# A change to a kernel

A Trainium2 kernel in raw Bass. Each change is traced through the code before it is run; then its result is given, and at the end why.

## The inputs

From the reference program:

~~~python
kernel_name = 'mk_decoder_preln_d1_seqx_r8_c416c8'
~~~

The reference program's inputs, by name, type and shape:

~~~text
x: float32 [64, 64, 128]
ctx_1024: float32 [64, 64, 128]
mask_BxSxS2_if1: int32 [64, 64, 64]
L0_attn_wq: float32 [128, 128]
L0_attn_bq: float32 [128]
L0_attn_wk: float32 [128, 128]
L0_attn_bk: float32 [128]
L0_attn_wv: float32 [128, 128]
L0_attn_bv: float32 [128]
L0_attn_wo: float32 [128, 128]
L0_attn_bo: float32 [128]
L0_xattn_qw: float32 [128, 128]
L0_xattn_qb: float32 [128]
L0_xattn_kw: float32 [128, 128]
L0_xattn_kb: float32 [128]
L0_xattn_vw: float32 [128, 128]
L0_xattn_vb: float32 [128]
L0_xattn_ow: float32 [128, 128]
L0_xattn_ob: float32 [128]
L0_ffn_centroids: float32 [8, 128]
L0_ffn_ln_g: float32 [8, 128]
L0_ffn_ln_b: float32 [8, 128]
L0_ffn_w1: float32 [8, 512, 128]
L0_ffn_b1: float32 [8, 512]
L0_ffn_w2: float32 [8, 128, 512]
L0_ffn_b2: float32 [8, 128]
~~~

## The kernel

This version passes the check below. Parts that the changes do not touch are left out, as marked.

~~~python
import concourse.bass as bass
from concourse import mybir
from contextlib import ExitStack
B, S, D, H = 64, 64, 128, 16
HD = D // H
E, F = 8, 512
P = 128
T = B * S
NT = T // P
CHUNK = 512
UNITS = CHUNK // P
SEQS = CHUNK // S
NCH = T // CHUNK
# ... lines 14 to 24 left out
CAP = T + P
SPARE = FT - NT
PADS = (E + SPARE) * P
WCOLS = F + F + FC + D
PH = 4
ITERS = NCH // 2
# ... lines 31 to 38 left out
def decoder_layer(nc, x, tok_ids, pad_ids, ctx_in, mask_q, mask_k, wts, bias_cols, bv_cols, bo_rows, consts, centro, ln_g, ln_b,
                  w1t, w2t, b1c, b2, out):
    f32, f16, bf16, i32 = mybir.dt.float32, mybir.dt.float16, mybir.dt.bfloat16, mybir.dt.int32
    ALU, ACT, AX = mybir.AluOpType, mybir.ActivationFunctionType, mybir.AxisListType
    es = ExitStack()
    with es:
# ... lines 45 to 48 left out
        xs_dram = nc.dram_tensor("sorted_in", (E * CAP + SPARE * P, D + 1), f32, kind="Internal").ap()
        ys_dram = nc.dram_tensor("results", (T + PADS, D), f32, kind="Internal").ap()
# ... lines 51 to 63 left out
        bor = sb("bor", [1, 2, D])
        bo_eff = sb("bo_eff", [P, 2, D])
# ... lines 66 to 71 left out
        xin = [sb(f"xin{i}", [P, UNITS, D]) for i in range(2)]
        cin = [sb(f"cin{i}", [P, UNITS, D]) for i in range(2)]
        x1 = [sb(f"x1_{i}", [P, UNITS, D]) for i in range(2)]
        xb = [sb(f"xb{i}", [P, UNITS, D]) for i in range(2)]
# ... lines 76 to 81 left out
        mraw = [sb(f"mraw{i}", [P, 2, UNITS, S], i32) for i in range(2)]
# ... lines 83 to 89 left out
        xn = sb("xn", [P, UNITS, D])
# ... lines 91 to 109 left out
        x2 = sb("x2", [P, NT, D])
        pads = sb("pads", [P, E + SPARE])
        toks = sb("toks", [P, NT])
        xhat = [sb(f"xhat{i}", [P, UNITS, D + 1]) for i in range(2)]
        ybuf = wpack[:, :, :].rearrange("p e c -> p (e c)")[:, 0:NT * D].rearrange("p (t d) -> p t d", d=D)
# ... lines 115 to 119 left out
        xl = late_sb(2, UNITS, D)
# ... lines 121 to 126 left out
        oh = sb("oh", [P, E, UNITS])
        inc = sb("inc", [P, E, UNITS])
        row = [sb(f"row{i}", [P, E, UNITS]) for i in range(4)]
        carry = sb("carry", [P, E])
        posf = sb("posf", [P, UNITS])
        pos = [sb(f"pos{i}", [P, UNITS], i32) for i in range(2)]
# ... lines 133 to 145 left out
        et = sb("et", [P, FT], i32)
        trow = sb("trow", [P, FT], i32)
        padrow = sb("padrow", [P, E], i32)
        padsrc = late_sb(0, E, D + 1)
        wb = [kbd_mem[i // 3][:, (i % 3) * 2 * WCOLS:(i % 3 + 1) * 2 * WCOLS].bitcast(f32) for i in range(4)] + [late_sb(2, WCOLS)]
        xt = [late_sb(0, D + 1) for i in range(RING)]
        xtT = [late_sb(1, P) for i in range(2)]
        hT = [late_sb(i, FC, P) for i in range(2)]
        yt = [late_sb(2, D + 1) for i in range(RING)]
# ... lines 155 to 163 left out
        spare, ln_own, ln_stats, rstd_own, rstd_ok = sem("spare"), sem("ln_own"), sem("ln_stats"), sem("rstd_own"), sem("rstd_ok")
        xn_ok, xb_ok = sem("xn_ok"), sem("xb_ok")
        p_mm, p_read = sem("p_mm"), [sem("p_read0"), sem("p_read1")]
        rope_ok, hi_ok, lo_ok = sem("rope_ok"), sem("hi_ok"), sem("lo_ok")
        kbd_ok = sem("kbd_ok")
        a_mm, mx_ok, b_mm, exp_ok, pv_mm = sem("a_mm"), sem("mx_ok"), sem("b_mm"), sem("exp_ok"), sem("pv_mm")
        rden_ok, on_ok, ot_mm, ot_ok, wo_mm, res_ok = (sem("rden_ok"), sem("on_ok"), sem("ot_mm"), sem("ot_ok"),
                                                       sem("wo_mm"), sem("res_ok"))
        b1_mm, b1_ok = sem("b1_mm"), sem("b1_ok")
        mv3_own, mv3_ok, r_own, r_ok = sem("mv3_own"), sem("mv3_ok"), sem("r_own"), sem("r_ok")
        xl_ok = sem("xl_ok")
        xhat_ok, base_ok = sem("xhat_ok"), sem("base_ok")
        table, route, amax_ok, sig_ok, oh_ok, rank_mm, rank_ok, et_ok = (sem("table"), sem("route"), sem("amax_ok"), sem("sig_ok"), sem("oh_ok"),
                                                                  sem("rank_mm"), sem("rank_ok"), sem("et_ok"))
        scattered, scaled = [sem("scattered0"), sem("scattered1")], sem("scaled")
        route2, pads_ok, pad_out, tok_ok, pos_seen = sem("route2"), sem("pads_ok"), sem("pad_out"), sem("tok_ok"), sem("pos_seen")
        wb_in = [sem(f"wb_in{r}") for r in range(RING)]
        xt_in = [sem(f"xt_in{r}") for r in range(RING)]
        yt_out = [sem(f"yt_out{r}") for r in range(RING)]
        xtT_mm, xtT_ok, h_mm, relu_act, relu_dve, y_mm, y_ok = (sem("xtT_mm"), sem("xtT_ok"), sem("h_mm"), sem("relu_act"),
                                                                sem("relu_dve"), sem("y_mm"), sem("y_ok"))
        yg_in = [sem(f"yg_in{c}") for c in range(NT // 4)]
        pad_in, yt_taken = sem("pad_in"), sem("yt_taken")
        out_ok, out_done = sem("out_ok"), sem("out_done")
        B1_COL = H * (HD + 1)
        wflat = wpack[:, :, :].rearrange("p e c -> p (e c)")
# ... lines 190 to 197 stand in the diff
        CROSS_ITEMS = [n for step in STEPS_CROSS for part in step for n in part]
        def items(k):
            return SELF_ITEMS if k % PH < 2 else CROSS_ITEMS
        def step_items(k, u, when):
            return (STEPS_SELF if k % PH < 2 else STEPS_CROSS)[u][when]
        BODY_USES = 2 * len(SELF_ITEMS) + 2 * len(CROSS_ITEMS)
        def pad_experts(engine, e0, e1):
            for e in range(e0, e1):
                first = engine.value_load(padrow[0:1, e:e + 1], min_val=e * CAP, max_val=e * CAP + T)
# ... lines 207 to 213 stand in the diff
        def place(k, item):
            return sum(len(items(j)) for j in range(k)) + items(k).index(item)
        def pbank(k, item):
            return place(k, item) % 2
        def written(it, k, item):
            return it * BODY_USES + (place(k, item) + 1)
        def earlier_read(it, k, item):
            return it * (BODY_USES // 2) + place(k, item) // 2
        def read_out(it, k, item):
            return it * (BODY_USES // 2) + (place(k, item) // 2 + 1)
        block = es.enter_context(nc.Block())
        @block.sync
        def _(sp):
            def load_x(row, k):
                sp.dma_start(xin[k % 2][:, :, :],
                             x[bass.ds(row, CHUNK), :].rearrange("(u p) d -> p u d", p=P)).then_inc(x_in[k % 2], 16)
            def load_ctx(row, k):
                sp.dma_start(cin[k % 2][:, :, :],
                             ctx_in[bass.ds(row, CHUNK), :].rearrange("(u p) d -> p u d", p=P)).then_inc(c_in[k % 2], 16)
            def load_masks(row, k):
                for side, m in enumerate((mask_q, mask_k)):
                    sp.dma_start(mraw[k % 2][:, side, :, :],
                                 m[bass.ds(row, CHUNK), :].rearrange("(u p) s -> p u s", p=P)).then_inc(m_in[k % 2], 16)
            sp.dma_start(cst[:, :], consts).then_inc(w_in, 16)
            load_x(0 * CHUNK, 0)
# ... lines 239 to 252 left out
            for e in range(E):
                sp.dma_start(wpack[:, e, F:2 * F].rearrange("p (c d) -> p c d", c=FC),
                             w2t[e, :, :].rearrange("(c p) d -> p c d", p=P)).then_inc(ffw_in, 16)
                sp.dma_start(wpack[:, e, 2 * F + FC:WCOLS], b2[e:e + 1, :].to_broadcast([P, D])).then_inc(ffw_in, 16)
            with sp.Fori(0, ITERS - 1) as it:
                for k in range(2):
                    row = ((it + 1) * 2 + k) * CHUNK
                    sp.wait_ge(xn_ok, it * PH + (k + 3))
                    load_x(row, k)
                    sp.wait_ge(p_mm, written(it, k + 2, "C"))
                    load_ctx(row, k + 2)
                    sp.wait_ge(madd_ok, it * 2 + (k + 1))
                    load_masks(row, k + 2)
# ... lines 266 to 272 left out
            def load_tile(tile, r):
                expert = sp.value_load(et[0:1, bass.ds(tile, 1)], min_val=0, max_val=E - 1)
                col = sp.snap(expert * WCOLS)
                sp.dma_start(wb[r][:, :], wflat[:, bass.ds(col, WCOLS)]).then_inc(wb_in[r], 16)
# ... lines 277 to 297 left out
        def _(pe):
            def item(it, k, name):
                if name in "LAR":
                    if k > PH - 1:
                        {"L": transpose_rows, "A": affinity, "R": ranks}[name](it, k - 1)
                    else:
                        pe.wait_ge(p_read[pbank(k, name)], earlier_read(it, k, name))
                        pe.sem_inc(p_read[pbank(k, name)], 1)
# ... lines 306 to 308 left out
                par, bk = k % 2, bankP[pbank(k, name)]
                if place(k, name) > 1 or k > 0:
                    pe.wait_ge(p_read[pbank(k, name)], earlier_read(it, k, name))
                self_attn = k % PH < 2
                src = xnT if self_attn else cxT
                if name == "T":
# ... lines 315 to 321 left out
                elif name[0] == "S":
                    part, g = "KQ".index(name[1]), int(name[2])
# ... lines 324 to 328 left out
                elif name in ("V0", "V1"):
                    for j in range(4):
                        seq = 4 * int(name[1]) + j
                        last = nc.tensor.matmul(bk[:, j * D:(j + 1) * D], src[:, seq, :, :].rearrange("p a s -> p (a s)"),
                                                w[:, WV if self_attn else XV, :], start=True, stop=True)
                else:
                    for n in {"K": ("T",) if self_attn else ("C",), "Q": () if self_attn else ("T",)}.get(name, ()):
                        pe.wait_ge(p_read[pbank(k, n)], read_out(it, k, n))
                    wi = {"Q": WQ, "Qr": WQR, "K": WK, "Kr": WKR}[name] if self_attn else {"Q": XQ, "K": XK}[name]
                    last = nc.tensor.matmul(bk[:, :].rearrange("p (b s) -> p b s", b=SEQS), w[:, wi, :], (xnT if name[0] == "Q" else src)[:, :, 0, :], start=True, stop=True)
                last.then_inc(p_mm, 1)
            UB = PH * UNITS
            def bank_for(it, k, name):
                kk, nm = finish_place(it, k, name)
                pe.wait_ge(p_read[pbank(kk, nm)], earlier_read(it, kk, nm))
                return bankP[pbank(kk, nm)]
            def transpose_rows(it, k):
                bk = bank_for(it, k, "L")
# ... lines 347 to 350 left out
            def affinity(it, k):
                bk = bank_for(it, k, "A")
                kl, nl = finish_place(it, k, "L")
                pe.wait_ge(p_read[pbank(kl, nl)], read_out(it, kl, nl))
# ... lines 355 to 357 left out
            def ranks(it, k):
                bk = bank_for(it, k, "R")
                pe.wait_ge(oh_ok, finished(it, k))
                ohf = oh[:, :, :].rearrange("p e t -> p (e t)")
                nc.tensor.matmul(bk[:, 0:E * UNITS], tri, ohf, start=True, stop=True)
                nc.tensor.matmul(bk[:, E * UNITS:2 * E * UNITS], ones[:, :], ohf, start=True, stop=True).then_inc(p_mm, 1)
            def scores(it, k, u):
# ... lines 365 to 369 left out
                if u == 0:
                    for name in ("SQ2", "SQ3"):
                        pe.wait_ge(p_read[pbank(k, name)], read_out(it, k, name))
                for h in range(2):
# ... lines 374 to 376 left out
                    if cross:
                        nc.tensor.matmul(bankA[h][:, :], idb[:, :], madd[par][:, 0, u, :].unsqueeze(1).broadcast_to([P, 8, S]),
# ... lines 379 to 387 left out
            def scores_t(it, k, u, b):
# ... lines 389 to 393 left out
                for pr in range(PAIRS):
                    for t in range(2):
                        nc.tensor.matmul(bankB[b][t * S:(t + 1) * S, pr * S:(pr + 1) * S],
                                         mx[u % 2][:, 2 * pr + t:2 * pr + t + 1].broadcast_to([P, S]),
# ... lines 398 to 402 left out
                if k % PH > 1:
                    last = nc.tensor.matmul(bankB[b][:, :], dupid[b][:, :, :].rearrange("p a s -> p (a s)"),
                                            madd[par][:, 1, u, :].unsqueeze(1).broadcast_to([P, PAIRS, S]),
                                            start=False, stop=True, skip_group_check=True)
                last.then_inc(b_mm, 1)
            def attend(it, k, u):
                par = k % 2
                if u % 2 == 0:
                    name = "V1" if u else "V0"
                    pe.wait_ge(p_read[pbank(k, name)], read_out(it, k, name))
# ... lines 413 to 431 left out
                    for c in range(FC):
                        last = nc.tensor.matmul(bankO[:, B1_COL + e * FC + c:B1_COL + e * FC + c + 1],
                                                w1raw[:, e, c * P:(c + 1) * P], lnb[:, e:e + 1], start=True, stop=True)
                last.then_inc(b1_mm, 1)
            pe.sem_inc(pv_mm, PV0)
            for s in (ot_mm, b_mm, h_mm):
                pe.sem_inc(s, START)
            pe.sem_inc(y_mm, Y0)
            pe.wait_ge(w_in, 80)
            pe.wait_ge(setup_dve, 8)
            for a in range(2):
                nc.tensor.matmul(bankY[:, a * P:(a + 1) * P], bvc[:, a:a + 1].broadcast_to([P, P]), w[:, WO if a == 0 else XO, :],
                                 start=True, stop=False)
                last = nc.tensor.matmul(bankY[:, a * P:(a + 1) * P], ones[0:1, :], bor[0:1, a, :], start=False, stop=True)
            last.then_inc(bo_mm, 1)
            for name in items(0)[:-1]:
                item(0, 0, name)
            scores(0, 0, 0)
            pe.wait_ge(bo_done, 1)
            hidden_bias(0, E // 2)
            def phase(it, k, last=False):
                for u in range(UNITS):
                    ahead = not last
                    scores_t(it, k, u, 0)
                    if k or u:
                        out_transpose(it, *((k, u - 1) if u else (k - 1, UNITS - 1)))
# ... lines 458 to 464 stand in the diff
                    if ahead or u < UNITS - 1:
# ... lines 466 to 475 stand in the diff
                    for name in step_items(k + 1, u, 2) if ahead else ():
                        item(it, k + 1, name)
            phase(0, 0)
            with pe.Fori(0, ITERS - 1) as it:
                for k in range(1, PH + 1):
                    phase(it, k)
            for k in range(1, PH):
                phase(ITERS - 1, k, k == PH - 1)
            out_transpose(ITERS - 1, PH - 1, UNITS - 1)
            out_project(ITERS - 1, PH - 1, UNITS - 1)
            transpose_rows(ITERS - 1, PH)
            affinity(ITERS - 1, PH)
            ranks(ITERS - 1, PH)
            pe.wait_ge(on_ok, NT * 2 + START)
            hidden_bias(E // 2, E)
            pe.wait_ge(b1_ok, 1)
            def up_t(i, j):
                pe.wait_ge(xt_in[j % RING], i * (FU // RING * 16) + (j // RING + 1) * 16)
                pe.wait_ge(xtT_ok, i * FU + (j - 1 + XT0))
                nc.tensor.transpose(bankA[j % 2][:, 0:P], xt[j % RING][:, 0:D], ident).then_inc(xtT_mm, 1)
            def up(i, j):
                pe.wait_ge(xtT_ok, i * FU + (j + 1 + XT0))
                pe.wait_ge(wb_in[j % RING], i * (FU // RING * 16) + (j // RING + 1) * 16)
                pe.wait_ge(relu_act, i * FU + (j - 1 + RELU0))
                pe.wait_ge(relu_dve, i * FU + (j - 1 + Y0))
                for c in range(FC):
# ... lines 502 to 505 left out
            def down(i, j):
# ... lines 507 to 510 left out
                for c in range(FC):
                    last = nc.tensor.matmul(dst[:, 0:D], hT[j % 2][:, c, :], wb[j % RING][:, F + c * P:F + (c + 1) * P],
# ... lines 513 to 528 left out
        def _(act):
# ... lines 530 to 535 left out
            def copy_rows(it, k, name, dst):
                act.wait_ge(p_mm, written(it, k, name))
                nc.scalar.activation(dst[:, :, :, :], bankP[pbank(k, name)][:, :].rearrange("p (b s) -> p b s", b=SEQS)
                                     .unsqueeze(2).broadcast_to([P, SEQS, 2, S]), ACT.Copy).then_inc(p_read[pbank(k, name)], 1)
            def high(it, k, part):
# ... lines 541 to 544 left out
                else:
                    bk = bankP[pbank(k, name)]
# ... lines 547 to 550 left out
                    nc.scalar.activation(p32[part][:, :], bk[:, :], ACT.Identity, bias=bias).then_inc(p_read[pbank(k, name)], 1)
            def values(it, k, name):
                bk, j = bankP[pbank(k, name)], int(name[1])
# ... lines 554 to 560 left out
                ins.then_inc(p_read[pbank(k, name)], 1)
            def stack(it, k, name):
                bk, g = bankP[pbank(k, name)], int(name[2])
                act.wait_ge(p_mm, written(it, k, name))
                nc.scalar.activation((ks if name[1] == "K" else qs[k % 2])[:, g, :], bk[0:STK, :], ACT.Copy)\
                    .then_inc(p_read[pbank(k, name)], 1)
            def copy_rows_t(it, k):
                kk, nm = finish_place(it, k, "L")
                act.wait_ge(p_mm, written(it, kk, nm))
                nc.scalar.activation(xlT[:, :, :].rearrange("p a d -> p (a d)"), bankP[pbank(kk, nm)][:, :], ACT.Copy)\
                    .then_inc(p_read[pbank(kk, nm)], 1)
# ... lines 572 to 575 left out
            def prepare(it, k, names):
                for name in names:
                    if name == "T":
                        copy_rows(it, k, name, xnT)
                    elif name == "C":
                        copy_rows(it, k, name, cxT)
                    elif name in ("K", "Q"):
                        high(it, k, 0 if name == "K" else 1)
                    elif name in ("SK0", "SK1", "SK2", "SK3", "SQ0", "SQ1", "SQ2", "SQ3"):
                        stack(it, k, name)
                    elif name == "L" and k > PH - 1:
                        copy_rows_t(it, k - 1)
                    elif name in ("V0", "V1"):
                        values(it, k, name)
            act.wait_ge(bo_mm, 1)
            nc.scalar.activation(bo_eff[:, :, :].rearrange("p a d -> p (a d)"), bankY[:, 0:2 * P], ACT.Copy).then_inc(bo_done, 1)
            act.wait_ge(v9_ok, 1)
            prepare(0, 0, items(0)[:-1])
            def expert_rows(it, k):
                act.wait_ge(scattered[k - 3], it * (16 * UNITS) + 16)
                for u in range(UNITS):
                    ins = nc.scalar.activation(xhat[k - 3][:, u, 0:D], xl[:, u, :], ACT.Copy, scale=r2[:, u:u + 1])
                ins.then_inc(xhat_ok, 1)
            def phase(it, k, last=False):
                for u in range(UNITS):
                    ahead = not last
                    exps(it, k, u, 0)
                    if ahead and u == 2:
                        prepare(it, k + 1, ["K"])
# ... lines 605 to 611 stand in the diff
                    if k > 2 and u == 3:
                        expert_rows(it, k)
                    if ahead:
                        prepare(it, k + 1, [n for n in step_items(k + 1, u, 2) if n != "K"])
            phase(0, 0)
            with act.Fori(0, ITERS - 1) as it:
                for k in range(1, PH + 1):
                    phase(it, k)
            for k in range(1, PH):
                phase(ITERS - 1, k, k == PH - 1)
            copy_rows_t(ITERS - 1, PH)
            expert_rows(ITERS - 1, PH)
            act.wait_ge(amax_ok, NCH)
            nc.scalar.activation(alpha[:, :], amax[:, :], ACT.Exp, scale=-1.0).then_inc(sig_ok, 1)
            act.wait_ge(pads_ok, 1)
            act.wait_ge(tok_ok, 1)
            pad_experts(act, E // 2, E)
            for par in range(2):
                act.wait_ge(scattered[par], 16 + ITERS * 16 * UNITS)
            act.wait_ge(pad_out, 16 * E)
            act.wait_ge(et_ok, 1)
            def load_rows(tile, r):
                first = act.value_load(trow[0:1, bass.ds(tile, 1)], min_val=0, max_val=E * CAP + (SPARE - 1) * P)
                act.dma_start(xt[r][:, :], xs_dram[bass.ds(first, P), :]).then_inc(xt_in[r], 16)
            def copy_tile_t(i, j):
                act.wait_ge(xtT_mm, i * FU + (j + 1))
# ... lines 638 to 662 left out
        def _(dve):
# ... lines 664 to 676 left out
            nc.vector.tensor_copy(carry[:, :], cst[:, C_REGION:C_REGION + E])
            nc.vector.tensor_scalar(negid[:, :], ident, -1.0, None, ALU.mult).then_inc(setup_dve, 1)
# ... lines 679 to 706 left out
            def norm(it, k):
                if k > 0:
                    dve.wait_ge(p_mm, written(it, k - 1, "T"))
                dve.wait_ge(rstd_ok, it * PH + (k + 1))
                for u in range(UNITS):
                    ins = nc.vector.tensor_scalar(xn[:, u, :], rows(k, u), mv[:, u, 0:1], rstd[:, u:u + 1], ALU.subtract, ALU.mult)
                ins.then_inc(xn_ok, 1)
            def rotate(it, k, name):
                part = 0 if name[0] == "K" else 1
                if name in ("K", "Q") and k > 0:
# ... lines 717 to 719 left out
                bi = {"Q": 0, "Qr": 1, "K": 2, "Kr": 3}[name]
                col = C_SIN if rot else C_COS
                nc.vector.scalar_tensor_tensor(
                    (t_sin if rot else p32)[part][:, :].rearrange("p (b s) -> p b s", b=SEQS),
                    bankP[pbank(k, name)][:, :].rearrange("p (b s) -> p b s", b=SEQS), bcol[:, bi:bi + 1],
                    cst[:, col:col + S].unsqueeze(1).broadcast_to([P, SEQS, S]), ALU.add, ALU.mult).then_inc(p_read[pbank(k, name)], 1)
            def mask_terms(it, k):
                dve.wait_ge(m_in[k % 2], it * 32 + 32)
                dve.wait_ge(b_mm, it * 2 * UB + ((k - 1) * 2 * UNITS + START))
                nc.vector.tensor_scalar(madd[k % 2][:, :, :, :], mraw[k % 2][:, :, :, :], 0.0, MASKED, ALU.is_equal, ALU.mult)\
                    .then_inc(madd_ok, 1)
            def mask_keys(it, k, rest):
                if not rest:
                    for name in ("SK2", "SK3"):
                        dve.wait_ge(p_read[pbank(k, name)], read_out(it, k, name))
# ... lines 735 to 737 left out
                for s in range(GH):
                    ins = nc.vector.tensor_scalar(kbd[k % 2][:, :, seqs, s, :],
                                                  ks[:, :, :].rearrange("p g (b t) -> p g b t", b=SEQS)[:, :, seqs, :],
                                                  cst[0:STK, C_MASK + s:C_MASK + s + 1], None, ALU.mult)
                ins.then_inc(kbd_ok, 1)
            def maxima(it, k, u):
                if k > 0 or u > 0:
                    dve.wait_ge(b_mm, it * 2 * UB + (2 * (k * UNITS + u) - 2 + START))
                for h in range(2):
                    dve.wait_ge(a_mm, it * 2 * UB + (2 * (k * UNITS + u) + h + 1))
                    nc.vector.tensor_reduce(mx[u % 2][:, 8 * h:8 * h + 8], bankA[h][:, :].rearrange("p (h t) -> p h t", t=S),
                                            AX.X, ALU.max).then_inc(mx_ok, 1)
            def normalise(it, k, u):
# ... lines 751 to 755 left out
                nc.vector.tensor_tensor(on[:, :, :], o9[:, :, 0:HD], rden[:, :].unsqueeze(2).broadcast_to([P, H, HD]),
                                        ALU.mult).then_inc(on_ok, 1)
            def stack(it, k, name):
                bk, g = bankP[pbank(k, name)], int(name[2])
                dve.wait_ge(p_mm, written(it, k, name))
                nc.vector.tensor_copy((ks if name[1] == "K" else qs[k % 2])[:, g, :], bk[0:STK, :])\
                    .then_inc(p_read[pbank(k, name)], 1)
# ... lines 763 to 765 left out
            def residual(it, k, u):
# ... lines 767 to 771 left out
                else:
                    dst = x2[:, bass.ds(it * (2 * UNITS) + ((k % 2) * UNITS + u), 1), :].rearrange("p a d -> p (a d)")
                nc.vector.tensor_tensor(dst, bankY[:, P:2 * P], xb[k % 2][:, u, :], ALU.add).then_inc(res_ok, 1)
# ... lines 775 to 778 left out
            for name in ("K", "Kr", "Q", "Qr"):
# ... lines 780 to 783 left out
            def out_stats(it, k, u):
                dve.wait_ge(res_ok, it * UB + (k * UNITS + u + 1 + START))
                nc.vector.memset(scratch[:, 1:2], 0.0).then_inc(spare, 1)
                ins = nc.vector.bn_stats(stat3[:, u, :], x2[:, bass.ds(it * (2 * UNITS) + ((k % 2) * UNITS + u), 1), :]
# ... lines 788 to 796 left out
            def third_norm(it, k):
                dve.wait_ge(b1_mm, 1)
                dve.wait_ge(scaled, 1)
                dve.wait_ge(xhat_ok, finished(it, k) - 1 + START)
                dve.wait_ge(base_ok, finished(it, k) - 1 + START)
                dve.wait_ge(r_ok, finished(it, k))
                for u in range(UNITS):
                    ins = nc.vector.tensor_scalar(xl[:, u, :], x2[:, bass.ds(it * (2 * UNITS) + ((k - 3) * UNITS + u), 1), :]
                                                  .rearrange("p a d -> p (a d)"), mv3[:, u, 0:1], r1[:, u:u + 1],
                                                  ALU.subtract, ALU.mult)
                ins.then_inc(xl_ok, 1)
            STEPS_A, STEPS_R = 4, 7
            def first_expert(it, k):
                n = [0]
                def chained(ins):
                    n[0] += 1
                    ins.then_inc(route, 1)
                    dve.wait_ge(route, it * (2 * STEPS_A) + ((k - 3) * STEPS_A + n[0]))
                kk, nm = finish_place(it, k, "A")
                dve.wait_ge(p_mm, written(it, kk, nm))
                nc.vector.tensor_copy(aff[:, :, :], bankP[pbank(kk, nm)][:, 0:UNITS * E].rearrange("p (u e) -> p u e", e=E))\
                    .then_inc(p_read[pbank(kk, nm)], 1)
                dve.wait_ge(p_read[pbank(kk, nm)], read_out(it, kk, nm))
                chained(nc.vector.tensor_reduce(amaxc[:, :], aff[:, :, :], AX.X, ALU.max))
                chained(nc.vector.tensor_tensor(eq[:, :, :], aff[:, :, :], amaxc[:, :].unsqueeze(2).broadcast_to([P, UNITS, E]), ALU.is_ge))
                chained(nc.vector.tensor_tensor(eqr[:, :, :], eq[:, :, :],
                                                cst[:, C_RANK:C_RANK + E].unsqueeze(1).broadcast_to([P, UNITS, E]), ALU.mult))
                chained(nc.vector.tensor_reduce(sel[:, :], eqr[:, :, :], AX.X, ALU.max))
# ... lines 825 to 838 stand in the diff
                chained(nc.vector.tensor_tensor_scan(inc[:, :, :].rearrange("p e t -> p (e t)"), cst[:, C_SEG:C_SEG + E * UNITS],
# ... lines 840 to 854 stand in the diff
                else:
                    out_stats(it, pk, pu)
            def phase(it, k, last=False, more=True):
                for u in range(UNITS):
                    ahead = not last
                    pk, pu = (k, u - 1) if u else (k - 1, UNITS - 1)
                    if k or u:
                        copy_out_t(it, pk, pu)
                        if (k, u) == (2, 1):
                            for half in range(2):
                                dve.wait_ge(scattered[half], 16)
                        residual(it, pk, pu)
                    if ahead and u == 2 and (k + 1) % PH < 2:
                        rotate(it, k + 1, "Q")
                        rotate(it, k + 1, "Qr")
                    if ahead and u == UNITS - 1:
# ... lines 871 to 878 stand in the diff
                        moments(it, k + 1)
# ... lines 880 to 886 stand in the diff
                            norm(it, k + 1)
                        if u == 1 and (k + 1) % PH < 2:
                            rotate(it, k + 1, "K")
                            rotate(it, k + 1, "Kr")
                        if u == 1 and (k + 1) % PH > 1:
                            mask_terms(it, k + 1)
                        if u == 2 and (k + 2) % PH < 2 and more:
                            for v in range(UNITS):
# ... lines 895 to 902 stand in the diff
            with dve.Fori(0, ITERS - 1) as it:
                for k in range(1, PH + 1):
                    phase(it, k)
            for k in range(1, PH):
                phase(ITERS - 1, k, k == PH - 1, False)
            copy_out_t(ITERS - 1, PH - 1, UNITS - 1)
            residual(ITERS - 1, PH - 1, UNITS - 1)
            stats_unit(ITERS - 1, PH - 1, UNITS - 1)
# ... lines 911 to 917 stand in the diff
                ins.then_inc(table, 1)
                dve.wait_ge(table, step[0])
            nc.vector.tensor_copy(padrow[:, :], carry[:, :]).then_inc(pads_ok, 1)
            chained(nc.vector.tensor_tensor(count[:, :], carry[:, :], cst[:, C_REGION:C_REGION + E], ALU.subtract))
            chained(nc.vector.tensor_scalar(gt[:, :], cst[:, C_IOTA:C_IOTA + NT], float(P), None, ALU.mult))
            chained(nc.vector.tensor_tensor(gt2[:, :, :], count[:, :].unsqueeze(2).broadcast_to([P, E, NT]),
                                            gt[:, :].unsqueeze(1).broadcast_to([P, E, NT]), ALU.is_gt))
            chained(nc.vector.tensor_reduce(ntile[:, :], gt2[:, :, :], AX.X, ALU.add))
            chained(nc.vector.tensor_tensor_scan(tinc[:, :], ones[:, 0:E], ntile[:, :], 0.0, ALU.mult, ALU.add))
            chained(nc.vector.tensor_tensor(geq[:, :, :], cst[:, C_IOTA:C_IOTA + FT].unsqueeze(2).broadcast_to([P, FT, E]),
                                            tinc[:, :].unsqueeze(1).broadcast_to([P, FT, E]), ALU.is_ge))
            chained(nc.vector.tensor_reduce(etf[:, :], geq[:, :, :], AX.X, ALU.add))
            chained(nc.vector.tensor_scalar(etm[:, :], etf[:, :], float(E - 1), None, ALU.min))
            nc.vector.tensor_copy(et[:, :], etm[:, :])
            chained(nc.vector.tensor_scalar(delta[:, :], ntile[:, :], -float(P), float(CAP), ALU.mult, ALU.add))
            chained(nc.vector.tensor_tensor(gdel[:, :, :], geq[:, :, :], delta[:, :].unsqueeze(1).broadcast_to([P, FT, E]), ALU.mult))
            chained(nc.vector.tensor_reduce(trf[:, :], gdel[:, :, :], AX.X, ALU.add))
            chained(nc.vector.scalar_tensor_tensor(trf[:, :], cst[:, C_IOTA:C_IOTA + FT], float(P), trf[:, :], ALU.mult, ALU.add))
            nc.vector.tensor_copy(trow[:, :], trf[:, :]).then_inc(et_ok, 1)
            dve.wait_ge(b1_mm, 2)
            nc.vector.tensor_tensor(wpack[:, :, 2 * F:2 * F + FC], bankO[:, B1_COL:B1_COL + E * FC].rearrange("p (e c) -> p e c", e=E),
                                    b1raw[:, :, :], ALU.add).then_inc(b1_ok, 1)
            dve.wait_ge(sig_ok, 1)
            chained(nc.vector.tensor_scalar(amax[:, :], alpha[:, :], 1.0, None, ALU.add))
            chained(nc.vector.reciprocal(alpha[:, :], amax[:, :]))
            dve.sem_inc(relu_dve, Y0)
            dve.sem_inc(y_ok, Y0)
            def hidden(i, j):
                dve.wait_ge(h_mm, i * FU + (j + 1 + START))
                dve.wait_ge(y_mm, i * FU + (j - 1 + Y0))
                for c in range(2, FC):
                    ins = nc.vector.tensor_scalar(hT[j % 2][:, c, :], bankP[j % 2][:, (c - 2) * P:(c - 1) * P],
                                                  wb[j % RING][:, 2 * F + c:2 * F + c + 1], 0.0, ALU.add, ALU.max)
                ins.then_inc(relu_dve, 1)
            def result(i, j, reused=True):
# ... lines 953 to 956 left out
                nc.vector.tensor_tensor(yt[j % RING][:, 0:D], (bankO, bankY)[j % 2][:, 0:D], wb[j % RING][:, 2 * F + FC:WCOLS], ALU.add)
                nc.vector.tensor_copy(yt[j % RING][:, D:D + 1].bitcast(i32), xt[j % RING][:, D:D + 1].bitcast(i32)).then_inc(y_ok, 1)
# ... lines 959 to 969 left out
            for t in range(NT):
                dve.wait_ge(yg_in[t // 4], 16)
                nc.vector.scalar_tensor_tensor(x2[:, t, :], ybuf[:, t, :], alpha[:, t:t + 1], x2[:, t, :],
                                               ALU.mult, ALU.add).then_inc(out_ok, 1)
        @block.gpsimd
        def _(pool):
# ... lines 976 to 979 left out
            more = x2[:, :, :].rearrange("p t d -> p (t d)")[:, 0:(FT - NT) * (D + 1)].rearrange("p (t d) -> p t d", d=D + 1)
            pool.dma_start(pads[:, :].bitcast(i32), pad_ids).then_inc(pad_in, 16)
            pool.dma_start(toks[:, :].bitcast(i32), tok_ids).then_inc(pad_in, 16)
            nc.gpsimd.memset(more[:, :, 0:D], 0.0)
            pool.wait_ge(pad_in, 32)
            nc.gpsimd.tensor_copy(more[:, :, D:D + 1].rearrange("p t d -> p (t d)").bitcast(i32), pads[:, E:E + SPARE].bitcast(i32))\
                .then_inc(setup_pool, 1)
            pool.wait_ge(setup_pool, 1)
            for half in range(2):
                part = slice(half * SPARE // 2, (half + 1) * SPARE // 2)
                pool.dma_start(xs_dram[E * CAP + part.start * P:E * CAP + part.stop * P, :].rearrange("(u p) d -> p u d", p=P),
                               more[:, part, :]).then_inc(scattered[half], 16)
            def rows(k):
                return (xin if k % PH < 2 else x1)[k % 2]
            def prepare_rows(it, k):
# ... lines 995 to 997 left out
                nc.gpsimd.tensor_tensor(ve[:, :], mv[:, :, 1], eps_col[:, :], ALU.add).then_inc(rstd_own, 1)
# ... lines 999 to 1004 left out
                nc.gpsimd.tensor_tensor(xb[k % 2][:, :, :], rows(k)[:, :, :],
                                        bo_eff[:, (k % PH) // 2, :].unsqueeze(1).broadcast_to([P, UNITS, D]),
                                        ALU.add).then_inc(xb_ok, 1)
            def low(it, k, part):
                name = "KQ"[part]
                if k % PH < 2:
                    pool.wait_ge(p_read[pbank(k, name + "r")], read_out(it, k, name + "r"))
                    if k > 0:
                        pool.wait_ge(lo_ok, it * (PH * 2) + (k * 2 - 1 + part))
                    nc.gpsimd.tensor_tensor(p32[part][:, :], p32[part][:, :], t_sin[part][:, :], ALU.add).then_inc(rope_ok, 1)
                    pool.wait_ge(hi_ok, it * (PH * 2) + (k * 2 + part + 1))
                else:
                    pool.wait_ge(p_read[pbank(k, name)], read_out(it, k, name))
# ... lines 1018 to 1022 left out
            for e in range(E):
                last = nc.gpsimd.tensor_tensor(wpack[:, e, 0:F], w1raw[:, e, :], lng[:, e:e + 1].broadcast_to([P, F]), ALU.mult)
            last.then_inc(scaled, 1)
            def deviations(it, k):
                count = [(k - 3) * 5]
                def chained(ins):
                    count[0] += 1
                    ins.then_inc(r_own, 1)
                    pool.wait_ge(r_own, it * 10 + count[0])
                pool.wait_ge(mv3_ok, finished(it, k))
                chained(nc.gpsimd.tensor_tensor(rtmp[:, :], mv3[:, :, 1], eps_col[:, :], ALU.add))
                chained(nc.gpsimd.tensor_tensor(r1[:, :], rtmp[:, :], minus_half[:, :], ALU.pow))
                chained(nc.gpsimd.tensor_tensor(rtmp[:, :], r1[:, :], r1[:, :], ALU.mult))
                chained(nc.gpsimd.tensor_tensor(rtmp[:, :], rtmp[:, :], mv3[:, :, 1], ALU.mult))
                chained(nc.gpsimd.tensor_tensor(rtmp[:, :], rtmp[:, :], eps_col[:, :], ALU.add))
                pool.wait_ge(xhat_ok, finished(it, k) - 1 + START)
                nc.gpsimd.tensor_tensor(r2[:, :], rtmp[:, :], minus_half[:, :], ALU.pow).then_inc(r_ok, 1)
            def add_rows(it, k):
                pool.wait_ge(xl_ok, finished(it, k))
                part = x2[:, bass.ds(it * (2 * UNITS) + (k - 3) * UNITS, UNITS), :]
                nc.gpsimd.tensor_tensor(part, part, xl[:, :, :], ALU.add).then_inc(base_ok, 1)
            def scatter(it, k):
                pool.wait_ge(xhat_ok, finished(it, k) + START)
                nc.gpsimd.tensor_tensor(spare_pool[:, 0:1], eps_col[:, 0:1], eps_col[:, 0:1], ALU.add).then_inc(pos_seen, 1)
                pool.wait_ge(rank_ok, finished(it, k))
                nc.gpsimd.tensor_tensor(spare_pool[:, 1:2], eps_col[:, 0:1], eps_col[:, 0:1], ALU.add).then_inc(pos_seen, 1)
                for u in range(UNITS):
                    pool.indirect_dma_start(xs_dram, bass.IndirectOffsetOnAxis(ap=pos[k - 3][:, u:u + 1], axis=0),
                                            xhat[k - 3][:, u, :], None).then_inc(scattered[k - 3], 16)
# ... lines 1052 to 1066 left out
            with pool.Fori(0, ITERS - 1) as it:
                for k in range(1, PH + 1):
                    phase(it, k)
            for k in range(1, PH):
                phase(ITERS - 1, k, PH - 1 - k)
            deviations(ITERS - 1, PH)
            add_rows(ITERS - 1, PH)
            nc.gpsimd.memset(padsrc[:, :, 0:D], 0.0)
            nc.gpsimd.tensor_copy(padsrc[:, :, D:D + 1].rearrange("p t d -> p (t d)").bitcast(i32), pads[:, 0:E].bitcast(i32))\
                .then_inc(tok_ok, 1)
            scatter(ITERS - 1, PH)
            with pool.Fori(0, FT // FU) as i:
                for j in range(FU):
                    pool.wait_ge(y_ok, i * FU + (j + 1 + Y0))
                    nc.gpsimd.tensor_tensor(spare_pool[:, j:j + 1], eps_col[:, 0:1], eps_col[:, 0:1], ALU.add).then_inc(yt_taken, 1)
                    pool.indirect_dma_start(ys_dram, bass.IndirectOffsetOnAxis(ap=yt[j % RING][:, D:D + 1].bitcast(i32), axis=0),
                                            yt[j % RING][:, 0:D], None).then_inc(yt_out[j % RING], 16)
def kernel(**inputs):
# ... lines 1085 to 1087 left out
    a = {k: np.asarray(v) for k, v in inputs.items()}
    rot = np.arange(D).reshape(H, 2, HD // 2)[:, ::-1].reshape(D)
    wq, wk = a["L0_attn_wq"], a["L0_attn_wk"]
    wts = np.stack([m.T for m in (wq, wq[rot], wk, wk[rot], a["L0_attn_wv"], a["L0_attn_wo"],
# ... lines 1092 to 1101 left out
    consts[:, C_COS:C_COS + S] = np.tile(np.cos(emb).T, (H, 1))
    consts[:, C_SIN:C_SIN + S] = np.tile((np.sin(emb) * sign).T, (H, 1))
# ... lines 1104 to 1109 left out
    arrays = {
        "x": a["x"].reshape(T, D),
        "tok_ids": np.arange(T, dtype=np.int32).reshape(NT, P).T,
        "pad_ids": T + np.arange(PADS, dtype=np.int32).reshape(-1, P).T,
        "ctx": a["ctx_1024"].reshape(T, D),
        "mask_q": a["mask_BxSxS2_if1"].reshape(T, S), "mask_k": a["mask_BxSxS2_if1"].transpose(0, 2, 1).reshape(T, S), "wts": wts, "bias_cols": bias_cols,
        "bv_cols": np.stack([a["L0_attn_bv"], a["L0_xattn_vb"]], axis=1),
        "bo_rows": np.stack([a["L0_attn_bo"], a["L0_xattn_ob"]])[None],
        "consts": consts, "centro": a["L0_ffn_centroids"].T, "ln_g": a["L0_ffn_ln_g"].T, "ln_b": a["L0_ffn_ln_b"].T,
# ... lines 1119 to 1123 left out
    for name, value in arrays.items():
        feed[f"in_{name}"] = np.ascontiguousarray(value)
        args.append(nc.dram_tensor(f"in_{name}", value.shape, mybir.dt.from_np(value.dtype), kind="ExternalInput").ap())
    out = nc.dram_tensor("out", (T, D), mybir.dt.float32, kind="ExternalOutput").ap()
    decoder_layer(nc, *args, out)
    r = run_bass_kernel_spmd(nc, [feed], core_ids=[0])
    return r.results[0]["out"].reshape(B, S, D)
~~~

## The check

Each version is built for the chip and then run in the instruction-level simulator with its race detector on. The run must end, and the outputs must be finite and agree with the reference within bounds. A version can fail by a data race, a semaphore race, a deadlock, NaN or inf, wrong values, a read of memory that it has not written, or a refusal by the build. The simulator fills memory that was never written with NaN and refuses most reads of bytes that still belong to an earlier tile. The race detector takes semaphore waits and drains, with what follows from them, as order. Queue order serves between TensorE's matmuls and transposes, except in the row-tile case below; on another engine it does not order a compute instruction's write after an earlier compute instruction's read, whatever the distance. It also counts as data races, when nothing orders them, two engines on one PSUM bank and 32-partition quadrant, reads included; two matmuls from different row tiles of one tiling mode into one bank and quadrant; and two Pool instructions in which different Q7 cores both read or both write the same 16 partitions, the cores being counted from each operand's start partition. A wait on an engine's compute instruction covers its earlier compute instructions. Most reads of SBUF or PSUM bytes last written under another tensor's name are refused, padding included.

## Change 1, to the kernel above

~~~diff
--- before.py
+++ after.py
@@ -190,8 +190,8 @@
         START = 1
         EXP0, PV0 = 2, 4
         XT0, RELU0, Y0 = 2, 2, 4
-        STEPS_SELF = [[[], [], []], [[], ["T"], ["K", "Kr"]], [["Q", "Qr"], [], ["SK0", "SK1", "SK2", "SK3"]],
-                      [["SQ0", "SQ1", "SQ2", "SQ3", "L"], ["A"], ["V0", "R"]], [["V1"]]]
+        STEPS_SELF = [[[], [], []], [[], ["T"], ["K", "Kr"]], [["L", "Q", "Qr"], ["A"], ["SK0", "SK1", "SK2", "SK3", "R"]],
+                      [["SQ0", "SQ1", "SQ2", "SQ3"], [], ["V0"]], [["V1"]]]
         STEPS_CROSS = [[[], [], []], [[], ["C", "T"], ["K"]], [["Q"], [], ["SK0", "SK1", "SK2", "SK3"]],
                        [["SQ0", "SQ1", "SQ2", "SQ3"], [], ["V0"]], [["V1"]]]
         SELF_ITEMS = [n for step in STEPS_SELF for part in step for n in part]
@@ -207,7 +207,7 @@
                 engine.dma_start(xs_dram[bass.ds(first, P), :], padsrc[:, e, :]).then_inc(pad_out, 16)
         def finish_place(it, k, name):
             if isinstance(it, int) and it == ITERS - 1:
-                return PH, {"L": "T", "A": "K", "R": "Kr"}[name] if k < PH else {"L": "Q", "A": "Qr", "R": "SK0"}[name]
+                return PH, items(PH)["LAR".index(name) + (0 if k < PH else 3)]
             return k + 1, name
         def finished(it, k):
             return it * 2 + (k - 2)
@@ -458,7 +458,7 @@
                     scores_t(it, k, u, 1)
                     if k or u:
                         out_project(it, *((k, u - 1) if u else (k - 1, UNITS - 1)))
-                    if last and u == 3:
+                    if last and u == 2:
                         transpose_rows(it, k)
                     for name in step_items(k + 1, u, 0) if ahead else ():
                         item(it, k + 1, name)
@@ -466,10 +466,10 @@
                         scores(it, k + (u + 1) // UNITS, (u + 1) % UNITS)
                     for name in step_items(k + 1, u, 1) if ahead else ():
                         item(it, k + 1, name)
-                    if last and u == 3:
+                    if last and u == 2:
                         affinity(it, k)
                     attend(it, k, u)
-                    if last and u == 3:
+                    if last and u == 2:
                         ranks(it, k)
                     if u == 0:
                         item(it, k, "V1")
@@ -605,7 +605,7 @@
                     exps(it, k, u, 1)
                     if u == 0:
                         values(it, k, "V1")
-                    if last and u == 3:
+                    if last and u == 2:
                         copy_rows_t(it, k)
                     if ahead:
                         prepare(it, k + 1, step_items(k + 1, u, 0) + step_items(k + 1, u, 1))
@@ -825,14 +825,26 @@
                 nc.vector.tensor_tensor(oh[:, :, :], sel[:, :].unsqueeze(1).broadcast_to([P, E, UNITS]),
                                         cst[:, C_RANK:C_RANK + E].unsqueeze(2).broadcast_to([P, E, UNITS]), ALU.is_equal).then_inc(oh_ok, 1)
                 nc.vector.tensor_copy(amax[:, bass.ds(it * (2 * UNITS) + (k - 3) * UNITS, UNITS)], amaxc[:, :]).then_inc(amax_ok, 1)
-            def positions(it, k):
-                n = [0]
+            def positions(it, k, begin):
+                n = [0 if begin else 2]
                 def chained(ins):
                     n[0] += 1
                     ins.then_inc(route2, 1)
                     dve.wait_ge(route2, it * (2 * STEPS_R) + ((k - 3) * STEPS_R + n[0]))
                 kk, nm = finish_place(it, k, "R")
                 bk = bankP[pbank(kk, nm)]
+                if not begin:
+                    dve.wait_ge(p_read[pbank(kk, nm)], read_out(it, kk, nm))
+                    chained(nc.vector.tensor_tensor(row[2][:, :, :], row[1][:, :, :],
+                                                    carry[:, :].unsqueeze(2).broadcast_to([P, E, UNITS]), ALU.add))
+                    chained(nc.vector.tensor_tensor(carry[:, :], carry[:, :], inc[:, :, UNITS - 1], ALU.add))
+                    chained(nc.vector.tensor_tensor(row[3][:, :, :], row[2][:, :, :], oh[:, :, :], ALU.mult))
+                    chained(nc.vector.tensor_reduce(posf[:, :], row[3][:, :, :].rearrange("p e t -> p t e"), AX.X, ALU.add))
+                    dve.wait_ge(scattered[k - 3], it * (16 * UNITS) + 16)
+                    chained(nc.vector.tensor_copy(xhat[k - 3][:, :, D:D + 1].rearrange("p t d -> p (t d)").bitcast(i32),
+                                                  toks[:, bass.ds(it * (2 * UNITS) + (k - 3) * UNITS, UNITS)].bitcast(i32)))
+                    nc.vector.tensor_copy(pos[k - 3][:, :], posf[:, :]).then_inc(rank_ok, 1)
+                    return
                 flat = [r[:, :, :].rearrange("p e t -> p (e t)") for r in row]
                 pre, tot = bk[:, 0:E * UNITS], bk[:, E * UNITS:2 * E * UNITS]
                 dve.wait_ge(p_mm, written(it, kk, nm))
@@ -840,15 +852,6 @@
                                                      tot, 0.0, ALU.mult, ALU.add))
                 chained(nc.vector.tensor_tensor(flat[0], inc[:, :, :].rearrange("p e t -> p (e t)"), tot, ALU.subtract))
                 nc.vector.tensor_tensor(flat[1], flat[0], pre, ALU.add).then_inc(p_read[pbank(kk, nm)], 1)
-                dve.wait_ge(p_read[pbank(kk, nm)], read_out(it, kk, nm))
-                chained(nc.vector.tensor_tensor(row[2][:, :, :], row[1][:, :, :], carry[:, :].unsqueeze(2).broadcast_to([P, E, UNITS]), ALU.add))
-                chained(nc.vector.tensor_tensor(carry[:, :], carry[:, :], inc[:, :, UNITS - 1], ALU.add))
-                chained(nc.vector.tensor_tensor(row[3][:, :, :], row[2][:, :, :], oh[:, :, :], ALU.mult))
-                chained(nc.vector.tensor_reduce(posf[:, :], row[3][:, :, :].rearrange("p e t -> p t e"), AX.X, ALU.add))
-                dve.wait_ge(scattered[k - 3], it * (16 * UNITS) + 16)
-                chained(nc.vector.tensor_copy(xhat[k - 3][:, :, D:D + 1].rearrange("p t d -> p (t d)").bitcast(i32),
-                                              toks[:, bass.ds(it * (2 * UNITS) + (k - 3) * UNITS, UNITS)].bitcast(i32)))
-                nc.vector.tensor_copy(pos[k - 3][:, :], posf[:, :]).then_inc(rank_ok, 1)
             def stats_unit(it, pk, pu):
                 if pk % PH < 2:
                     row_stats(it, pk + 2, pu)
@@ -871,8 +874,10 @@
                         mask_keys(it, k + 1, False)
                     if ahead or u < UNITS - 1:
                         maxima(it, k + (u + 1) // UNITS, (u + 1) % UNITS)
+                    if k > 2 and u == 2:
+                        first_expert(it, k)
                     if k > 2 and u == 3:
-                        first_expert(it, k)
+                        positions(it, k, False)
                     if k or u:
                         stats_unit(it, pk, pu)
                     if ahead and u == 0:
@@ -880,7 +885,7 @@
                     normalise(it, k, u)
                     if k > 2 and u == 0:
                         out_moments(it, k)
-                    if k > 2 and u == 2:
+                    if k > 2 and u == 1:
                         third_norm(it, k)
                     if ahead:
                         if u == 0:
@@ -895,8 +900,8 @@
                                 row_stats(it, k + 2, v)
                         if u == UNITS - 1:
                             mask_keys(it, k + 1, True)
-                    if k > 2 and u == 3:
-                        positions(it, k)
+                    if k > 2 and u == 2:
+                        positions(it, k, True)
             for u in range(UNITS):
                 row_stats(0, 1, u)
             phase(0, 0)
@@ -911,7 +916,8 @@
             out_moments(ITERS - 1, PH)
             third_norm(ITERS - 1, PH)
             first_expert(ITERS - 1, PH)
-            positions(ITERS - 1, PH)
+            positions(ITERS - 1, PH, True)
+            positions(ITERS - 1, PH, False)
             step = [0]
             def chained(ins):
                 step[0] += 1
~~~

### Trace

1. Hunks in order.
 a. `STEPS_SELF`: L, A, R move from step 3 to step 2. This changes places, `bankP` parity and `p_mm`/`p_read` counts.
 b. `finish_place`: the last trip takes `items(PH)[0..2]` or `[3..5]`.
 c. PE: on the last phase, `transpose_rows`, `affinity` and `ranks` run at u=2.
 d. ACT: `copy_rows_t` runs at u=2 on the last phase.
 e. DVE: `positions` is split by `begin`; `route2`, `inc`, `row`, `carry`, `oh`, `pos`, `xhat` are touched.
 f. DVE: `first_expert` moves to u=2, `positions(False)` goes to u=3, `third_norm` moves to u=1, `positions(True)` goes to the end of u=2.
 g. The tail makes two `positions` calls.

2. Places. SELF_ITEMS is now T0 K1 Kr2 L3 Q4 Qr5 A6 SK0 7 SK1 8 SK2 9 SK3 10 R11 SQ0 12 SQ1 13 SQ2 14 SQ3 15 V0 16 V1 17, which is 18 items as before. CROSS_ITEMS has 14, so BODY_USES = 64 and every phase begins on bank 0. PE issues step 2 as L, Q, Qr, scores(3), A, attend, SK0..SK3, R, the same order as the places, so `written` counts correctly.

3. Does the last trip keep that order? For k=3 the names are T, K, Kr (places 0, 1, 2). For k=4 they are L, Q, Qr (3, 4, 5); the old names Q, Qr, SK0 also stood at 3, 4, 5. The PE tail issues transpose, affinity, ranks in that order, and ACT and DVE call the same function. `isinstance(it, int)` keeps loop trips on the `k + 1` branch. This closes.

4. Bank reuse. L (bank 1) waits for 1 read in its phase: K. Qr waits for 2: K, L. A (bank 0) waits for 3: T, Kr, Q. SK1 waits for 4, including A. R (bank 1) waits for 5: K, L, Qr, SK0, SK2. SQ1 waits for 6, including R. V1 waits for 8. Each use follows the previous read of its bank, so no two engines meet in one bank.

5. Placeholder items at k=0 and k=1: L waits `earlier_read` and then does `pe.sem_inc(p_read..., 1)`. In the prologue `p_read1` goes 1 (K), 2 (L), 3 (Qr). Could the L placeholder advance `p_mm` before Kr's matmul finishes? Lines 306 to 308, which would handle `p_mm`, are left out. The old order also had a real item of the other bank (SQ3) just before L, so the demand on those lines keeps its form. No printed line shows a fault. ACT's `prepare` skips L for k ≤ 3.

6. Deadlock search in phase k=3, trip `it`. DVE u=0: out_stats, out_moments. Pool deviations give `r_ok`. DVE u=1: third_norm gives `xl_ok`. PE u=2: L. ACT u=2: exps, high K, exps, then copy_rows_t ahead of high Q, since `prepare` follows step order. PE Qr needs L's read; ACT's preceding high K needs Pool's low K, which needs rotate Kr at DVE u=1. No cycle.

7. Continuing at u=2: DVE does rotate Q, rotate Qr, maxima(3), first_expert. PE issues scores(3) before A, so maxima is served first. A needs L's read (ACT) and Q's read (DVE, already past). first_expert gives `oh_ok`, which R waits for. R also needs SK2's read by ACT. DVE normalise(2) needs attend(2), issued before SK and R. positions(True) then waits for R's `p_mm`. Nothing in that chain waits for DVE beyond first_expert.

8. third_norm now precedes `rotate(it, k + 1, "K")` within u=1. Pool `low` waits for Kr's read, and third_norm waits for `r_ok` from deviations. Were Pool to run low K before deviations, they would block one another. Pool's phase body is in lines 1052 to 1066, left out. The printed tail shows only deviations, add_rows, scatter. `mv3_ok` arrives at u=0, ahead of the rotations, so deviations first is consistent. This stays an open risk rather than a finding.

9. third_norm's other waits: `xhat_ok` and `base_ok` at `finished - 1 + START`. For k=4 these come from phase 3: expert_rows at ACT u=3 and add_rows in Pool. Both finish without phase 4's u=1. `b1_mm` and `scaled` come from early work. The x2 rows it reads end with residual(k-1, 3) at u=0, and out_stats waits `res_ok`. Closed.

10. The `positions` split. Begin makes two chained steps (n = 1, 2). The second half starts at n = 2 and makes row[2], carry, row[3], posf, xhat: 3 to 7, and STEPS_R = 7. For it=1, k=4 the thresholds are 14+7+1 to 14+7+7. The increments are contiguous.

11. Between the halves, does anything overwrite `inc`, `row[1]` or `oh`? DVE does only u=3 copy_out, residual, mask_keys and maxima there; the next first_expert is a phase later. The second half waits `p_read ≥ read_out(R)`, 6 in that phase on bank 1. The seventh increment, SQ1, needs PE to have seen 6, so the wait is met by R's own read. row[1] is therefore complete.

12. Write after read on DVE in the next phase: `oh` is rewritten after the route2 wait for step 5, `inc` after step 4, `amaxc` and `sel` after any route2 wait, since a wait covers earlier instructions. `posf`, read last by the `pos` copy, is covered by the next first_expert's route waits. PE's read of `oh` is covered by the begin half's `p_mm` wait.

13. `xhat` column D and `pos`: `dve.wait_ge(scattered[k - 3], it*64 + 16)` stays before both writes. Scatter for this trip waits `rank_ok`, so it cannot count early. ACT expert_rows at u=3 now follows copy_rows_t at u=2, which carries `xl` and `r2` order.

14. PSUM operands: scan and subtract take `tot` with an SBUF partner, and the add takes `pre`. The Trainium skill allows one PSUM tensor input per VectorE instruction, and this is respected.

15. Last phase k=3: PE, ACT and DVE all run the chain at u=2. The ranks (place 2, bank 0) need T's read from ACT copy_rows_t, issued there. first_expert has the same relation to scores(3). The tail's two halves follow first_expert(PH).

16. Weighing: counts, banks and reuse all close. The riskiest new access is the second half's read of row[1] and `inc` one unit later, closed by `dve.wait_ge(p_read[pbank(kk, nm)], read_out(it, kk, nm))`. The residual danger is a deadlock through Pool's unprinted phase order. The forecast is a pass.

Verdict before the run: it passes the check (chance of passing: 75 in 100).

### Result

The version passed the check.

## Why change 1 passed

A near version deadlocked:

~~~text
DeadlockException: Deadlock detected!
simulate(): machine quiescent with 25 timeline(s) still parked — deadlock:
  core 0 I-154: parked on SemWait { wait: SyncWait { sync_type: semaphore, id: 163, ant_name: Some("pads_ok"), wait_mode: sem_ge_imm, wait_value: Some(1), wait_reg: None }, receive_overhead_ns: 0 }
  core 0 I-4247: parked on SemWait { wait: SyncWait { sync_type: semaphore, id: 126, ant_name: Some("p_read1"), wait_mode: sem_ge_imm, wait_value: Some(130), wait_reg: None }, receive_overhead_ns: 12 }
[cut]
~~~

From that version to this one:

~~~diff
--- before.py
+++ after.py
@@ -208,5 +208,5 @@
         def finish_place(it, k, name):
             if isinstance(it, int) and it == ITERS - 1:
-                return PH, {"L": "T", "A": "K", "R": "Kr"}[name] if k < PH else {"L": "Q", "A": "Qr", "R": "SK0"}[name]
+                return PH, items(PH)["LAR".index(name) + (0 if k < PH else 3)]
             return k + 1, name
         def finished(it, k):
~~~

The easiest place to break is the last trip, where the tail reuses phase `PH`'s numbering to place the finish items. The new `STEPS_SELF` gives T 0, K 1, Kr 2, L 3, Q 4, Qr 5, A 6, SK0 7. No Q, K or stack item of phase `PH` runs in the tail, so the six finish items must take places 0 to 5 in order. `items(PH)["LAR".index(name) + (0 if k < PH else 3)]` does that.

The near version kept the names `"Q"`, `"Qr"`, `"SK0"`, now places 4, 5, 7, and skipped place 3. With `ITERS` 4, `affinity` calls `bank_for` for Qr, and `earlier_read` gives 3*32 + 69//2 = 130. That is exactly the message's `p_read1` wait of 130. Bank 1 has had 3*32 + 32 reads plus K's, 129. The tail's `copy_rows_t` would also want `written` = 192 + 69 = 261, while only 260 items have been issued, so ACT would wait too; its read would count on bank 0 in any case, so nothing supplies the missing read of bank 1. The `pads_ok` waiter is likely a consequence: DVE never reaches the `padrow` copy. In the passing version L takes place 3 on bank 1 and asks for 129, which K's read supplies. The rule comes from the code's own counting, confirmed by the message.

On a chip. No chip run of this version is shown, and a pass in the simulator leaves that open.

The trace in hindsight. The forecast was right. Step 3 decided it: the last trip's names must be consecutive places in issue order, and the trace recounted 0 to 2 and 3 to 5, noting that the old names also stood at 3, 4, 5 (they did so in the old order). It did not work out what keeping them would do (a wait for 130 with 129 reads). The sums in steps 2, 4, 10 and 11 recount correctly. 

Step 8 rested on Pool's left-out phase body, step 5 on the left-out placeholder lines, and step 6 partly on the left-out start of `high`. The pass settles those doubts for deadlock in the simulator.

To carry over. When a change reorders a list whose indices serve as semaphore counts and bank parity, recheck every place that names items of that list by hand, above all the tail that issues only some of them: its places must be consecutive from the phase's start.
